# A change to a kernel

A Trainium2 kernel in raw Bass. Each change is traced through the code before it is run; then its result is given, and at the end why.

## The inputs

From the reference program:

~~~python
kernel_name = 'mk_gnn_preln_d1_gnn_r8_358d78'
_drawn_inputs = setup_inputs
def setup_inputs(seed: int=0):
    np.random.seed(seed)
    _w = jnp.asarray
    def _rec_inputs():
        import jax
        import jax.numpy as jnp
        _gk = jax.random.key(seed)
        x = -4.129e-05 + 1 * jax.random.normal(jax.random.fold_in(_gk, 1), (6250, 128), jnp.float32)
        src = jax.random.randint(jax.random.fold_in(_gk, 2), (200000,), 0, 6250, jnp.int32)
        dst = jax.random.randint(jax.random.fold_in(_gk, 3), (200000,), 0, 6250, jnp.int32)
        _o = jnp.argsort(dst, stable=True)
        src = src[_o]
        dst = dst[_o]
        edge_type_16 = jax.random.randint(jax.random.fold_in(_gk, 12), (200000,), 0, 16, jnp.int32)
        return (x, src, dst, edge_type_16)
    x, src, dst, edge_type_16 = _rec_inputs()
    def _L0_gnn_setup():
        import jax, jax.numpy as jnp
        import numpy as np
        N_NODES = 6250
        N_REL = 16
        EMB = 128
        N_BASES = 16
        N_EDGES = 125000
        key = jax.random.key(seed)
        ks = jax.random.split(key, 9)
        src = jax.random.randint(ks[0], (N_EDGES,), 0, N_NODES)
        rel = jax.random.randint(ks[1], (N_EDGES,), 0, N_REL)
        dst = jax.random.randint(ks[2], (N_EDGES,), 0, N_NODES)
        embeddings = jax.random.normal(ks[3], (N_NODES, EMB), dtype=jnp.float32)
        tokeys = jax.random.normal(ks[4], (EMB, EMB), dtype=jnp.float32) / np.sqrt(EMB)
        toqueries = jax.random.normal(ks[5], (EMB, EMB), dtype=jnp.float32) / np.sqrt(EMB)
        relations = jax.random.normal(ks[6], (N_REL, EMB), dtype=jnp.float32)
        comps = jax.random.normal(ks[7], (N_REL, N_BASES), dtype=jnp.float32) / np.sqrt(N_BASES)
        bases_w = jax.random.normal(ks[8], (N_BASES, EMB, EMB), dtype=jnp.float32) / np.sqrt(EMB)
        return {'src': src, 'rel': rel, 'dst': dst, 'embeddings': embeddings, 'tokeys': tokeys, 'toqueries': toqueries, 'relations': relations, 'comps': comps, 'bases_w': bases_w}
    _L0_gnn_all = _L0_gnn_setup()
    _L0_gnn_in = {k: v for k, v in _L0_gnn_all.items() if k in ('tokeys', 'toqueries', 'relations', 'comps', 'bases_w')}
    del _L0_gnn_all
    return {'x': x, 'src': src, 'dst': dst, 'edge_type_16': edge_type_16, 'L0_gnn_tokeys': _L0_gnn_in['tokeys'], 'L0_gnn_toqueries': _L0_gnn_in['toqueries'], 'L0_gnn_relations': _L0_gnn_in['relations'], 'L0_gnn_comps': _L0_gnn_in['comps'], 'L0_gnn_bases_w': _L0_gnn_in['bases_w']}
def setup_inputs(seed=0):
    import zlib
    import numpy as np
    out = dict(_drawn_inputs(seed))
    spreads = {}
    factors = {}
    for name, (base, spread) in spreads.items():
        noise = np.random.default_rng([zlib.crc32(name.encode()), seed]).standard_normal(out[name].shape)
        drawn = base * np.exp(spread * noise) if base else spread * noise
        out[name] = jnp.asarray(drawn.astype(out[name].dtype))
    for name, factor in factors.items():
        out[name] = (out[name] * factor).astype(out[name].dtype)
    return out
~~~

## The kernel

This version passes the check below. Parts that the changes do not touch are left out, as marked.

~~~python
from contextlib import ExitStack
import concourse.bass as bass
from concourse import mybir
from concourse.alu_op_type import AluOpType as ALU
ACT = mybir.ActivationFunctionType
AX = mybir.AxisListType
F32 = mybir.dt.float32
F16 = mybir.dt.float16
BF16 = mybir.dt.bfloat16
I32 = mybir.dt.int32
P = 128
EMB = 128
EPS = 1e-5
def program(nc, x, src, dst, rel, tokeys, toqueries, relations, comps, bases_w, out):
    N = x.shape[0]
    E = src.shape[0]
    R = relations.shape[0]
    NBASE = comps.shape[1]
    assert R == 16 and NBASE == 16 and x.shape[1] == EMB
    NB = -(-N // P)
    LASTN = N - (NB - 1) * P
    EP = 125
    NCOL = E // EP
# ... lines 24 to 43 stand in the diff
        def sem(name):
            return ctx.enter_context(nc.semaphore(name))
        bank = [ctx.enter_context(nc.psum_tensor(f"bank{i}", [P, 512], F32)) for i in range(8)]
        arena = sb("arena", [P, 3 * G * EMB], F32)
        Q = P // NBASE
        bases = arena[:, 0:EMB * EMB // Q].rearrange("p (h j) -> p h j", j=EMB)
        Gbuf = [arena[:, p * G * EMB:(p + 1) * G * EMB].rearrange("p (k i) -> p k i", k=G) for p in range(2)]
        OW = arena[:, 2 * G * EMB:3 * G * EMB].rearrange("p (k n) -> p k n", k=G)
        marks = arena[0:NB, 2 * G * EMB:3 * G * EMB]
        stage = sb("stage", [P, 8192], F32)
# ... lines 54 to 60 stand in the diff
        gen_nloc = stage[0:EP, 0:NCOL]
        gen_rel = stage[0:EP, NCOL:2 * NCOL]
        gen_cnt = stage[:, 4 * NCOL:4 * NCOL + NB * R]
        gen_cnt_half = [gen_cnt[:, k * HALF:(k + 1) * HALF] for k in range(2)]
        gen_w = stage[:, 4 * NCOL + NB * R:4 * NCOL + 2 * NB * R]
# ... lines 66 to 71 left out
        X = sb("X", [P, NB, EMB], F32)
# ... lines 73 to 78 left out
        q2 = sb("q2", [EP, NCOL, 2], F16)
# ... lines 80 to 82 left out
        iotaS = sb("iotaS", [EP, WIN], F16)
        iotaN = sb("iotaN", [P, P], BF16)
        identf = sb("identf", [P, P], F32)
        ident4k = sb("ident4k", [P, P], F16)
        ident16 = sb("ident16", [P, P], F16)
        identb = sb("identb", [P, P], BF16)
# ... lines 89 to 98 stand in the diff
        PAY = [pay_all[0:EP, p, :].rearrange("p (t x b) -> p t x b", t=TC, x=2) for p in range(2)]
        late = pay_all[:, :, :].rearrange("p a b -> p (a b)")
# ... lines 101 to 112 stand in the diff
        relT = sb("relT", [P, R], F32)
        compsT = sb("compsT", [NBASE, R], F32)
        spread = sb("spread", [NBASE, NBASE, P // NBASE], F32)
        QI = sb("QI", [P, 2], I32)
# ... lines 117 to 121 left out
        HT = [sb(f"HT{p}", [P, P], F32) for p in range(2)]
        SO = sb("SO", [P, 2 * P], F32)
        PR = [sb(f"PR{p}", [P, P], F32) for p in range(2)]
        V = sb("V", [P, NB, R], F32)
# ... lines 126 to 132 stand in the diff
        RI = sb("RI", [P, G], I32)
        IDX = [sb(f"IDX{p}", [P, G], I32) for p in range(2)]
        NLI = sb("NLI", [P, 2, G], I32)
        NLF = sb("NLF", [P, G], BF16)
        INV = sb("INV", [P, G], F32)
        RRF = sb("RRF", [P, G], BF16)
# ... lines 139 to 150 left out
        gen_bucket, gen_bw = small[:, 0:NB], small[:, 64:64 + NB]
        gen_r, gen_we = small[:, 128:128 + R], small[:, 160:161]
        gen_node = PR[0][0:EP, :]
        gen_nodeT = HT[0][:, 0:EP]
# ... lines 155 to 162 stand in the diff
            g_sum_mm g_added g_out g_stored""".split()
        s = {n: sem("s_" + n) for n in names}
        zst = [s["zst0"], s["zst1"]]
        rl = [s["rl0"], s["rl1"]]
# ... lines 167 to 170 left out
        def over_t(ap, n):
            return ap.unsqueeze(2).broadcast_to([ap.shape[0], ap.shape[1], n])
        def over_b(ap, n):
            return ap.unsqueeze(1).broadcast_to([ap.shape[0], n, *ap.shape[1:]])
        def pairs(ap):
# ... lines 176 to 185 stand in the diff
        TPB = (5, 6, 7)
        LKB = ((0, 1), (6, 7))
        def run_steps(eng, step, last):
            for i in range(4):
                step(i, i % 2)
            with eng.Fori(2, (NB - 1) // 2) as j:
                step(j * 2, 0)
                step(j * 2 + 1, 1)
            for i in range(NB - 1, last + 1):
                step(i, i % 2)
        def dyn(i):
            return not isinstance(i, int)
        block = ctx.enter_context(nc.Block())
        @block.sync
        def _(sp):
            ev = lambda a: a.rearrange("(p c) -> p c", p=EP)
            for k, a in enumerate((src, dst, rel)):
                sp.dma_start(raw[k][0:EK, :], ev(a)[0:EK, :]).then_inc(s["edges_in"], 16)
                sp.dma_start(raw[k][EK:EP, :], ev(a)[EK:EP, :]).then_inc(s["edges_in"], 16)
            for k in range(4):
                sp.dma_start(X[:, XB[k]:XB[k + 1], :], x[XB[k] * P:XB[k + 1] * P, :].rearrange("(b p) i -> p b i", p=P))\
                    .then_inc(x_in[k], 16)
                if k == 0:
                    sp.dma_start(bases.rearrange("p h j -> p (h j)"), bases_w.rearrange("b (q h) j -> (b q) (h j)", q=Q))\
                        .then_inc(s["bases_in"], 16)
            sp.wait_ge(s["const"], 1)
            LK = LASTN // 16 * 16
            sp.dma_start(X[0:LK, NB - 1, :], x[(NB - 1) * P:(NB - 1) * P + LK, :]).then_inc(x_in[4], 16)
# ... lines 214 to 220 stand in the diff
                sp.dma_start(zr, ZS[par][0:n, :]).then_inc(zst[par], 16)
            LOW = (HOLE - 1) // P // 2
            with sp.Fori(0, LOW) as j:
                store_z(j * 2, 0, 0)
                store_z(j * 2 + 1, 1, 0)
            with sp.Fori(LOW, (NB - 1) // 2) as j:
                store_z(j * 2, 0, 2)
                store_z(j * 2 + 1, 1, 2)
            store_z(NB - 1, 0, 2, LASTN)
            sp.wait_ge(s["scat"], NCH * 16)
# ... lines 231 to 246 stand in the diff
                    bucket(j * 2 + 2, 0)
                    bucket(j * 2 + 3, 1)
                bucket(NB - 1, 0)
                store_out(NB - 2, 1)
                store_out(NB - 1, 0, LASTN)
                sp.wait_ge(ost[0], 16 * ((NB + 1) // 2))
                sp.wait_ge(ost[1], 16 * (NB // 2))
            with sp.If(bad > 0):
                sp.wait_ge(zst[0], 16 * ((NB + 1) // 2))
                sp.wait_ge(zst[1], 16 * (NB // 2))
                for k, a in enumerate((src, dst, rel)):
                    sp.dma_start(raw[k], ev(a)).then_inc(s["g_edges"], 16)
                sp.wait_ge(s["g_out"], 1)
                sp.dma_start(out[0:(NB - 1) * P, :].rearrange("(b p) i -> p b i", p=P), X[:, 0:NB - 1, :])\
                    .then_inc(s["g_stored"], 16)
                sp.dma_start(out[(NB - 1) * P:N, :], X[0:LASTN, NB - 1, :]).then_inc(s["g_stored"], 16)
                sp.wait_ge(s["g_stored"], 32)
        @block.gpsimd
        def _(pool):
# ... lines 266 to 268 left out
            g.drain().then_inc(s["const"], 1)
            g.iota(iotaB[:], [[1, NBP]], base=0, channel_multiplier=0, allow_small_or_imprecise_dtypes=True)
            g.iota(iotaS[:], [[1, WIN]], base=0, channel_multiplier=0, allow_small_or_imprecise_dtypes=True)
            g.iota(iotaN[:], [[1, P]], base=0, channel_multiplier=0, allow_small_or_imprecise_dtypes=True)
            g.memset(identf[:], 0.0)
            g.memset(ident4k[:], 0.0)
            g.memset(ident16[:], 0.0)
            g.memset(identb[:], 0.0)
# ... lines 277 to 282 stand in the diff
            g.memset(epsc[:], EPS)
            g.iota(POSI[:], [[0, 1]], base=0, channel_multiplier=STRIDE)
            g.drain().then_inc(s["const"], 1)
            pool.wait_ge(s["const"], 2)
            g.tensor_copy(POS[:, 0:1], POSI[:])
            for t, fill in ((identf, 1.0), (ident4k, 4096.0), (ident16, 1.0), (identb, 1.0)):
                g.affine_select(out=t[:], in_=t[:], compare_op=ALU.not_equal, fill=fill, base=0,
                                pattern=[[-1, P]], channel_multiplier=1)
            g.affine_select(out=spread[:], in_=spread[:], compare_op=ALU.not_equal, fill=1.0, base=0,
                            pattern=[[1, NBASE], [0, Q]], channel_multiplier=-1)
            g.affine_select(out=before16[:], in_=before16[:], compare_op=ALU.is_gt, fill=0.0, base=0,
# ... lines 294 to 302 stand in the diff
                g.memset(Gbuf[p], 0.0).then_inc(s["marks_sb"], 1)
            def chunk_counts(i, par):
                pool.wait_ge(s["ncount"], i + 1)
                if dyn(i) or i >= 1:
                    pool.wait_ge(s["pos"], i)
                g.tensor_tensor(POS[:, bass.ds(i + 1, 1)], POS[:, bass.ds(i, 1)], COUNT[:, bass.ds(i, 1)], ALU.add)\
                    .then_inc(s["pos"], 1)
            def window_index(i, par):
                if dyn(i) or i >= 2:
                    pool.wait_ge(s["scat"], i * 16 - 16)
                g.tensor_copy(IDXW[par][:], POS[:, bass.ds(i, 1)]).then_inc(s["idxw"], 1)
            def scatter(i, par):
                pool.wait_ge(s["rec_sb"], i + 1)
                pool.wait_ge(s["idxw"], i + 1)
                if dyn(i) or i >= 1:
                    pool.wait_ge(s["scat"], i * 16)
# ... lines 319 to 325 stand in the diff
                if dyn(i) or i >= 2:
                    pool.wait_ge(s["rec_mm"], i - 1)
                g.tensor_tensor(PR[par][:], SO[:, 0:P], SO[:, P:2 * P], ALU.mult).then_inc(s["prod"], 1)
            def step(i, par):
# ... lines 330 to 339 left out
            pool.wait_ge(s["zrow"], 16)
            pool.wait_ge(s["nt_row"], 1)
            bad = pool.value_load(ROWI[0:1, 3 * NB:3 * NB + 1], min_val=0, max_val=16 * NB)
            with pool.If(bad < 1):
                def gather(b, par):
# ... lines 345 to 348 left out
                    pool.sem_inc(s["pool_go"], 1)
# ... lines 350 to 367 left out
            with pool.If(bad > 0):
                with pool.Fori(0, NCOL) as t:
                    pool.wait_ge(s["g_idx"], t + 1)
                    pool.sem_inc(s["pool_go"], 1)
# ... lines 372 to 374 left out
        def _(dve):
            v = nc.vector
            cnt = {}
            def chain(ins, name):
                cnt[name] = cnt.get(name, 0) + 1
                ins.then_inc(s[name], 1)
                dve.wait_ge(s[name], cnt[name])
# ... lines 382 to 390 left out
            chain(v.tensor_scalar(DST, DST, 1, None, ALU.bitwise_and), "edge")
            v.scalar_tensor_tensor(out=B, in0=DST, scalar=BIG, in1=B, op0=ALU.mult, op1=ALU.add).then_inc(s["edges_done"], 1)
            dve.wait_ge(s["const"], 4)
            chain(v.tensor_scalar(QI[:, 1:2], QI[:, 0:1], Q - 1, None, ALU.bitwise_and), "edge")
            chain(v.tensor_copy(stats[:, 0, 0:1], QI[:, 1:2]), "edge")
            chain(v.tensor_scalar(qmask[:], iotaN[:, 0:Q], stats[:, 0, 0:1], None, ALU.is_equal), "edge")
# ... lines 397 to 423 stand in the diff
                v.bn_stats(stats[:, b, :], X[:, b, :]).then_inc(s["stat"], 1)
            for b in range(NB):
                dve.wait_ge(s["stat"], b + 1)
                v.bn_aggr(mv[:, b, :], stats[:, b, :]).then_inc(s["varr"], 1)
            dve.wait_ge(s["stdd"], 1)
            v.reciprocal(rstd[:], std[:]).then_inc(s["ln"], 1)
            dve.wait_ge(s["ln"], 1)
            v.scalar_tensor_tensor(out=shift[:], in0=mv[:, :, 0], scalar=-1.0, in1=rstd[:], op0=ALU.mult, op1=ALU.mult)\
                .then_inc(s["ln"], 1)
            def payload(i, par, k):
                if dyn(i) or i >= 2:
                    dve.wait_ge(s["d_mm"], i - 1)
                half = (hi2, lo2)[k]
                v.tensor_tensor(PAY[par][:, :, k, :].rearrange("p t (c two) -> p t c two", two=2),
# ... lines 438 to 498 stand in the diff
                def records(b):
                    dve.wait_ge(s["rl_t"], b + 1)
                    if dyn(b) or b >= 1:
                        dve.wait_ge(s["dec"], b * 2)
                        dve.wait_ge(s["idx"], b)
                    v.tensor_copy(RI[:], bank[3][:, 0:G]).then_inc(s["ri"], 1)
                def tables(b, par):
# ... lines 506 to 511 left out
                    v.tensor_scalar(INV[:], RI[:], float(SENT), float(R), ALU.is_equal, ALU.mult).then_inc(s["inv"], 1)
# ... lines 513 to 518 left out
                    v.tensor_tensor(RRF[:], NLI[:, 1, :], INV[:], ALU.add).then_inc(s["rrf"], 1)
# ... lines 520 to 545 left out
                def weights(b, par):
                    dve.wait_ge(s["cs"], b + 1)
                    base = 10 * b
# ... lines 549 to 564 left out
                    for h in range(2):
                        half = slice(64 * h, 64 * h + 64)
# ... lines 567 to 683 left out
        def _(act):
# ... lines 685 to 690 left out
            a.copy(KQT[:].rearrange("p x k -> p (x k)"), bank[4][:, 0:256]).then_inc(s["kq_sb"], 1)
            act.wait_ge(s["kq_t"], 2)
            a.copy(relT[:], bank[5][:, 0:R]).then_inc(s["kq_sb"], 1)
            a.copy(compsT[:], bank[5][0:NBASE, 64:64 + R]).then_inc(s["kq_sb"], 1)
            for k, (half, whole, low) in enumerate(((q2, raw[3], 0.0), (hi2, raw[0], -BIG), (lo2, raw[4], -BIG))):
                act.wait_ge(s["edges_done"], k + 1)
                for c in range(2):
                    a.activation(half[:, :, c], whole, ACT.Copy, bias=low).then_inc(s["dup"], 1)
# ... lines 699 to 703 left out
            act.wait_ge(s["varr"], NB)
            act.wait_ge(s["const"], 4)
            a.activation(std[:], mv[:, :, 1], ACT.Sqrt, bias=epsc[:, 0:1]).then_inc(s["stdd"], 1)
            def normalise(i):
                if dyn(i) or i >= 1:
                    act.wait_ge(s["th"], i)
                a.activation(H[:], X[:, bass.ds(i, 1), :].rearrange("p a i -> p (a i)"), ACT.Identity,
                             bias=shift[:, bass.ds(i, 1)], scale=rstd[:, bass.ds(i, 1)]).then_inc(s["h"], 1)
            def relu_ht(i, par):
                act.wait_ge(s["th"], i + 1)
# ... lines 714 to 728 stand in the diff
                    act.wait_ge(s["prod"], i)
                a.copy(SO[:], bank[6][:, 0:2 * P]).then_inc(s["so_sb"], 1)
            def copy_d(i, par):
# ... lines 732 to 743 stand in the diff
                else:
                    a.copy(stats[0:1, 0, 0:1], stats[0:1, 0, 1:2]).then_inc(s["v"], 1)
            def copy_z(i, par):
                for k in range(4):
                    act.wait_ge(s["z_mm"], i * 4 + k + 1)
                    if k == 0 and (dyn(i) or i >= 2):
                        act.wait_ge(zst[par], z_total(i))
                    a.copy(ZS[par][:, k * 512:(k + 1) * 512], bank[4 + k % 2][:, :]).then_inc(s["z_sb"], 1)
            tot = {}
# ... lines 753 to 764 stand in the diff
                if dyn(i) or i + 1 < NB:
# ... lines 766 to 771 stand in the diff
                step(i, i % 2, (i // 2) * 16)
            with act.Fori(2, (NB - 1) // 2) as j:
                step(j * 2, 0, j * 16)
                step(j * 2 + 1, 1, j * 16)
            for i in range(NB - 1, NCH + 2):
                step(i, i % 2, (i // 2) * 16)
            act.wait_ge(s["nt_row"], 1)
            bad = act.value_load(ROWI[0:1, 3 * NB:3 * NB + 1], min_val=0, max_val=16 * NB)
            with act.If(bad < 1):
                def spread_relations(b, par):
# ... lines 782 to 784 left out
                    a.copy(ORD[:], OHR[par][:].unsqueeze(2).broadcast_to([P, G, 4, R])).then_inc(s["ord"], 1)
# ... lines 786 to 802 left out
            with act.If(bad > 0):
                with act.Fori(0, NCOL) as t:
                    act.wait_ge(s["g_turn_mm"], t + 1)
                    a.copy(gen_nodeT, bank[6][:, 0:EP]).then_inc(s["g_turned"], 1)
        @block.tensor
        def _(pe):
            t_ = nc.tensor
            pe.wait_ge(s["const"], 4)
            pe.wait_ge(s["w_in"], 64)
            t_.transpose(bank[4][:, 0:P], wload[:, 0, :], identf[:])
            t_.transpose(bank[4][:, P:2 * P], wload[:, 1, :], identf[:]).then_inc(s["kq_t"], 1)
# ... lines 814 to 821 left out
            for h in range(EMB // Q):
                mm = t_.matmul(bank[h // 4][:, (h % 4) * Q * R:(h % 4 + 1) * Q * R], bases[:, h, :],
                               compsD[:].rearrange("p q r -> p (q r)"), start=(h % 4 == 0), stop=True, skip_group_check=True)
# ... lines 825 to 853 stand in the diff
                    pe.wait_ge(s["so_sb"], i)
                t_.transpose(bank[6][:, 0:P], H[:], identf[:]).then_inc(s["th"], 1)
            def compact(i, par):
                pe.wait_ge(s["ohs"], i + 1)
# ... lines 858 to 870 stand in the diff
                t_.matmul(bank[6][:, 0:P], KQT[:, 0, :], HT[par][:], start=True, stop=True)
                t_.matmul(bank[6][:, P:2 * P], KQT[:, 1, :], HT[par][:], start=True, stop=True)\
                    .then_inc(s["so_mm"], 1)
            def messages(i, par):
                for k in range(4):
                    if dyn(i) or i >= 1 or k >= 2:
                        pe.wait_ge(s["z_sb"], i * 4 + k - 1)
                    t_.matmul(bank[4 + k % 2][:, :], HT[par][:], WT[:, 4 * k:4 * k + 4, :].rearrange("p r i -> p (r i)"),
                              start=True, stop=True).then_inc(s["z_mm"], 1)
            def records(i, par):
                pe.wait_ge(s["d_sb"], i + 1)
                if dyn(i) or i >= 1:
                    pe.wait_ge(s["rec_sb"], i)
                    pe.wait_ge(s["v"], i)
# ... lines 885 to 909 stand in the diff
            t_.matmul(bank[3][0:1, 3 * NB:3 * NB + 1], NT[:, 4:5], upto16[:, NB - 1:NB], start=True, stop=True)\
                .then_inc(s["nt_mm"], 1)
            pe.wait_ge(s["nt_row"], 1)
            bad = pe.value_load(ROWI[0:1, 3 * NB:3 * NB + 1], min_val=0, max_val=16 * NB)
            with pe.If(bad < 1):
                def turn_records(b, par, rl_total):
# ... lines 916 to 920 left out
                    pe.sem_inc(s["pe_go"], 1)
                    t_.transpose(bank[3][:, 0:G], RL[par][:], identf[0:G, 0:G]).then_inc(s["rl_t"], 1)
                def tables(b, par):
# ... lines 924 to 927 left out
                    for k in range(9):
                        n = min(8, G - k // 2 * 8)
                        mm = t_.matmul(bank[k % 2][0:n * R, :],
# ... lines 931 to 933 left out
                    mm.then_inc(s["cnt"], 1)
# ... lines 935 to 937 left out
                    for k in range(G // 2):
                        mm = t_.transpose(bank[TPB[k // 8]][:, :].bitcast(BF16)[:, k % 8 * P:(k % 8 + 1) * P],
# ... lines 940 to 949 left out
                def lookups(b):
                    pe.wait_ge(s["oht"], b * 3 + 3)
                    pe.wait_ge(s["bd"], b * 2 + 2)
                    for k in range(5):
                        if k >= 2:
                            pe.wait_ge(s["ow"], b * 9 + 2 * k - 2)
                        for m in range(4 if k < 4 else 2):
                            mm = t_.matmul(bank[LKB[k % 2][m // 2]][:, m % 2 * 2 * P:(m % 2 + 1) * 2 * P], ORT[:, 4 * k + m, :],
# ... lines 958 to 960 left out
                def aggregate(b, par):
# ... lines 962 to 966 left out
                    for k in range(G):
                        mm = t_.matmul(bank[2][:, 0:EMB], OW[:, k, :], Gbuf[par][:, k, :],
# ... lines 969 to 988 left out
            with pe.If(bad > 0):
                with pe.Fori(0, NCOL) as t:
                    pe.wait_ge(s["g_mask"], t * 4 + 4)
                    pe.wait_ge(s["g_counted"], t * 2 + 2)
                    for k in range(2):
                        mm = t_.matmul(bank[k][:, 0:HALF], gen_node, gen_br_flat[:, k * HALF:(k + 1) * HALF],
# ... lines 995 to 997 left out
                with pe.Fori(0, NCOL) as t:
# ... lines 999 to 1001 left out
                    for k in range(2):
                        mm = t_.matmul(bank[k][0:EP, 0:HALF], gen_nodeT, gen_w[:, k * HALF:(k + 1) * HALF],
# ... lines 1004 to 1028 left out
~~~

## The check

Each version is built for the chip and then run in the instruction-level simulator with its race detector on. The run must end, and the outputs must be finite and agree with the reference within bounds. A version can fail by a data race, a semaphore race, a deadlock, NaN or inf, wrong values, a read of memory that it has not written, or a refusal by the build. The simulator fills memory that was never written with NaN and refuses most reads of bytes that still belong to an earlier tile. The race detector takes semaphore waits and drains, with what follows from them, as order. Queue order serves between TensorE's matmuls and transposes, except in the row-tile case below; on another engine it does not order a compute instruction's write after an earlier compute instruction's read, whatever the distance. It also counts as data races, when nothing orders them, two engines on one PSUM bank and 32-partition quadrant, reads included; two matmuls from different row tiles of one tiling mode into one bank and quadrant; and two Pool instructions in which different Q7 cores both read or both write the same 16 partitions, the cores being counted from each operand's start partition. A wait on an engine's compute instruction covers its earlier compute instructions. Most reads of SBUF or PSUM bytes last written under another tensor's name are refused, padding included.

## Change 1, to the kernel above

~~~diff
--- before.py
+++ after.py
@@ -24,20 +24,26 @@
     TC = 32
     NCH = NCOL // TC
     assert E == EP * NCOL and NCOL == NCH * TC
-    WIN = 128
+    WIN = 80
     G = 36
     BCAP = G * P
     STRIDE = 2 * BCAP
     FLOOR = 32
-    NREC = NB * STRIDE + -(-E // P) * P + P
     BIG = 2048.0
     NBP = NB + NB % 2
+    NS = 2 * NBP
+    HC = TC // 2
+    GW = 8
+    NG = HC // GW
+    NREC = NS * STRIDE + P * WIN
     HOLE = int(2 * BIG) + 1
     SENT = HOLE << 11
     ZROWS = max(N, HOLE + 1) * R + 2 * R
     EK = EP // 16 * 16
     Z = nc.dram_tensor("Z_messages", (ZROWS, EMB), F32, kind="Internal").ap()
     stream = nc.dram_tensor("bucket_streams", (NREC // P, P), F32, kind="Internal").ap()
+    flat = stream.rearrange("(o a) p -> o (a p)", o=1)
+    by_window = stream.rearrange("a p -> (a p)").rearrange("(a w) -> a w", w=WIN)
     with ExitStack() as ctx:
         def sb(name, shape, dt):
             return ctx.enter_context(nc.sbuf_tensor(name, shape, dt))
@@ -54,7 +60,7 @@
         raw = [stage[0:EP, k * NCOL:(k + 1) * NCOL].bitcast(I32) for k in range(5)]
         ZS = [stage[:, p * 2048:(p + 1) * 2048] for p in range(2)]
         OHS = [stage[0:EP, 4096 + p * 2048:4096 + (p + 1) * 2048].bitcast(F16)
-               .rearrange("p (t s) -> p t s", s=WIN) for p in range(2)]
+               [:, 0:TC * WIN].rearrange("p (t s) -> p t s", s=WIN) for p in range(2)]
         OHN = [stage[:, p * G * 64:(p + 1) * G * 64].bitcast(BF16).rearrange("p (k n) -> p k n", k=G) for p in range(2)]
         HALF = NB * R // 2
         GCH = -(-NB * EMB // 512)
@@ -89,10 +95,11 @@
         before16 = sb("before16", [EP, EP], F16)
         ones16 = sb("ones16", [EP, 1], F16)
         OHB = [sb(f"OHB{p}", [EP, TC, NBP], F16) for p in range(2)]
-        TREE = [sb(f"TREE{p}", [EP, TC - 1, NBP], F16) for p in range(2)]
-        PFS = sb("PFS", [EP, TC, NBP], F16)
+        S8 = sb("S8", [EP, NG, NS], F16)
+        BT = [sb(f"BT{p}", [EP, 2, NG, NBP], F16) for p in range(2)]
+        LOC2 = sb("LOC2", [EP, NCOL, 2], F16)
         M = sb("M", [EP, TC, NBP], F16)
-        COUNT = sb("COUNT", [NB, NCH], F32)
+        COUNT = sb("COUNT", [NS, NCH], F32)
         RK16 = sb("RK16", [EP, TC], F16)
         RK2 = sb("RK2", [EP, TC, 2], F16)
         pay_all = sb("pay_all", [P, 2, TC * 2 * NBP], F16)
@@ -101,12 +108,15 @@
         ORT = late[:, 0:G // 2 * P].bitcast(BF16).rearrange("p (k e) -> p k e", e=P)
         BD = late[:, G // 2 * P:G // 2 * P + 2 * P].bitcast(BF16).rearrange("p (t n) -> p t n", t=2)
         own8 = late[:, G // 2 * P + 2 * P:G // 2 * P + 2 * P + 16 * P].bitcast(F32).rearrange("p (t n) -> p t n", t=8)
-        DS = [sb(f"DS{p}", [P, 2 * NBP], F16) for p in range(2)]
-        REC = [sb(f"REC{p}", [NB, WIN], F32) for p in range(2)]
-        POS = sb("POS", [NB, NCH + 1], F32)
-        POSI = sb("POSI", [NB, 1], I32)
-        MX = sb("MX", [NB, 1], F32)
-        IDXW = [sb(f"IDXW{p}", [NB, 1], I32) for p in range(2)]
+        same = [pay_all[0:EP, p, 0:2 * NCOL // GW * (GW - 1)] for p in range(2)]
+        DS = [sb(f"DS{p}", [WIN, 2 * NS], F16) for p in range(2)]
+        REC = [sb(f"REC{p}", [NS, WIN], F32) for p in range(2)]
+        POS = sb("POS", [NS, NCH + 1], F32)
+        POSI = sb("POSI", [NS, 1], I32)
+        MX = sb("MX", [NS, 1], F32)
+        ENDS = sb("ENDS", [NS, 2], F32)
+        both = sb("both", [NS, NB], F32)
+        IDXW = [sb(f"IDXW{p}", [NS, 1], I32) for p in range(2)]
         wload = sb("wload", [P, 2, EMB], F32)
         rload = sb("rload", [R, EMB + NBASE], F32)
         KQT = sb("KQT", [P, 2, EMB], F32)
@@ -126,7 +136,7 @@
         zrow = sb("zrow", [2 * R, EMB], F32)
         NT = sb("NT", [NB, 6], F32)
         NTI = sb("NTI", [NB, 2], I32)
-        ROWI = sb("ROWI", [1, 3 * NB + 1], I32)
+        ROWI = sb("ROWI", [1, 4 * NB + 1], I32)
         upto16 = sb("upto16", [NB, NB], F32)
         PARI = sb("PARI", [NB, 2], I32)
         RL = [sb(f"RL{p}", [G, P], F32) for p in range(2)]
@@ -155,8 +165,8 @@
         gen_rows = SO[0:EP, 0:EMB]
         gen_idx = RI[0:EP, 0:1]
         names = """const x_in0 x_in1 x_in2 x_in3 x_in4 w_in bases_in edges_in kq_t kq_sb wt_mm wt_sb comps_d edge edges_done
-            dup stat varr stdd ln ohb tree pf pfread ncount own fold m_sum rk ohs idxw mx pos pay d_mm d_sb rec_mm rec_sb scat
-            h th ht so_mm so_sb prod z_mm z_sb zst0 zst1 zrow v nt nt_mm nt_row marks_sb marks_st
+            dup loc stat varr stdd ln ohb s8 s8_sb bt bt_sb ncount own fold half m_sum rk ohs idxw mx pos pay d_mm d_sb rec_mm rec_sb scat
+            h th ht so_mm so_sb prod z_mm z_sb zst0 zst1 zrow v ends ends_mm nt nt_mm nt_row join sp_go marks_sb marks_st
             rl0 rl1 rl_t ri dec nlf idx inv rrf ohn ohr ord vr cnt cm cx cs masks x3 w w3 bd tp oht lk ow gat0 gat1 acc o ost0 ost1
             pool_go pe_go iota_p
             g_edges g_prep g_mask g_cnt_mm g_counted g_idx g_rows g_turn_mm g_turned g_lk g_own g_msg
@@ -176,10 +186,10 @@
             return ap.rearrange("p (c two) -> p c two", two=2)
         def over_pairs(ap, n):
             return ap.unsqueeze(2).broadcast_to([ap.shape[0], ap.shape[1], n, 2])
-        PT = TC // 4
-        PIECES = [(2, 2 * NBP), (1, 0), (7, 0), (0, 0)]
-        NCOUNT = bank[2][0:NB, 508:509]
-        S2, S4, S8, S16, ALL = 0, 16, 24, 28, 30
+        NCOUNT = bank[7][0:NS, 0:1]
+        S8M = bank[0][0:EP, 0:NG * NS]
+        BTM = bank[1][0:EP, 0:NG * NS]
+        DM = bank[2][0:WIN, 0:2 * NS]
         iotaP = bank[4][:, 0:P]
         CNT = bank[3][:, 64:64 + P]
         VT = bank[3][:, 64 + P:64 + 2 * P]
@@ -214,7 +224,7 @@
             sp.dma_start(X[LK:LASTN, NB - 1, :], x[(NB - 1) * P + LK:N, :]).then_inc(x_in[4], 16)
             sp.dma_start(Z[(HOLE - 1) * R:(HOLE + 1) * R, :], zrow[:, :]).then_inc(s["zrow"], 16)
             sp.wait_ge(s["marks_sb"], 1)
-            sp.dma_start(stream[0:NB * STRIDE // P, :].rearrange("(b s) p -> b (s p)", s=STRIDE // P)[:, 0:G * P], marks).then_inc(s["marks_st"], 16)
+            sp.dma_start(stream[NBP * STRIDE // P:(NBP + NB) * STRIDE // P, :].rearrange("(b s) p -> b (s p)", s=STRIDE // P)[:, 0:G * P], marks).then_inc(s["marks_st"], 16)
             def store_z(i, par, skip, n=P):
                 sp.wait_ge(s["z_sb"], i * 4 + 4)
                 zr = Z[bass.ds(i * (P * R) + skip * R, n * R), :].rearrange("(p r) i -> p (r i)", r=R)
@@ -231,16 +241,25 @@
             sp.wait_ge(s["nt_row"], 1)
             bad = sp.value_load(ROWI[0:1, 3 * NB:3 * NB + 1], min_val=0, max_val=16 * NB)
             with sp.If(bad < 1):
+                def join_halves(b):
+                    end = sp.value_load(ROWI[0:1, bass.ds(b + 3 * NB + 1, 1)], min_val=0, max_val=NB * STRIDE + BCAP)
+                    sp.dma_start(flat[:, bass.ds(end, BCAP)], flat[:, bass.ds((b + NBP) * STRIDE, BCAP)]).then_inc(s["join"], 16)
                 def bucket(b, par):
                     if dyn(b) or b < NB:
+                        sp.wait_ge(s["join"], b * 16 + 16)
+                        sp.sem_inc(s["sp_go"], 1)
+                        if dyn(b) or b + 1 < NB:
+                            join_halves(b + 1)
                         if dyn(b) or b >= 2:
                             sp.wait_ge(s["rl_t"], b - 1)
+                            sp.sem_inc(s["sp_go"], 1)
                         sp.dma_start(RL[par][:, :], stream[bass.ds(b * (STRIDE // P), G), :]).then_inc(rl[par], 16)
                     if dyn(b) or b >= 2:
                         store_out(b - 2, par)
                 def store_out(b, par, n=P):
                     sp.wait_ge(s["o"], b + 1)
                     sp.dma_start(out[bass.ds(b * P, n), :], O[par][0:n, :]).then_inc(ost[par], 16)
+                join_halves(0)
                 bucket(0, 0)
                 bucket(1, 1)
                 with sp.Fori(0, (NB - 1) // 2 - 1) as j:
@@ -277,6 +296,7 @@
             g.memset(before16[:], 1.0)
             g.memset(ones16[:], 1.0)
             g.memset(upto16[:], 16.0)
+            g.memset(both[:], 0.0)
             g.memset(spread[:], 0.0)
             g.iota(QI[:, 0:1], [[0, 1]], base=0, channel_multiplier=1)
             g.iota(PARI[:, 0:1], [[0, 1]], base=0, channel_multiplier=1)
@@ -294,9 +314,12 @@
                             pattern=[[1, EP]], channel_multiplier=-1)
             g.affine_select(out=upto16[:], in_=upto16[:], compare_op=ALU.is_ge, fill=0.0, base=0,
                             pattern=[[1, NB]], channel_multiplier=-1)
+            g.affine_select(out=both[:], in_=both[:], compare_op=ALU.not_equal, fill=1.0, base=0,
+                            pattern=[[-1, NB]], channel_multiplier=1)
             g.drain().then_inc(s["const"], 1)
             pool.wait_ge(s["const"], 3)
-            pool.sem_inc(s["const"], 1)
+            g.affine_select(out=both[:], in_=both[:], compare_op=ALU.not_equal, fill=1.0, base=-NBP,
+                            pattern=[[-1, NB]], channel_multiplier=1).then_inc(s["const"], 1)
             g.memset(marks, float(SENT)).then_inc(s["marks_sb"], 1)
             pool.wait_ge(s["wt_mm"], 4)
             for p in range(2):
@@ -319,7 +342,7 @@
                 else:
                     pool.wait_ge(s["marks_st"], 16)
                 pool.sem_inc(s["pool_go"], 1)
-                g.indirect_dma_start(stream, bass.IndirectOffsetOnAxis(IDXW[par][:, 0:1], 1), REC[par][:], None)\
+                g.indirect_dma_start(by_window, bass.IndirectOffsetOnAxis(IDXW[par][:, 0:1], 1), REC[par][:], None)\
                     .then_inc(s["scat"], 16)
             def key_query(i, par):
                 pool.wait_ge(s["so_sb"], i + 1)
@@ -397,27 +420,32 @@
             dve.wait_ge(s["kq_t"], 3)
             chain(v.tensor_copy(compsB[:], bank[5][:, 128:128 + R]), "edge")
             v.tensor_tensor(compsD[:], over_t(qmask[:], R), over_b(compsB[:], Q), ALU.mult).then_inc(s["comps_d"], 1)
-            NODES = ((S2, 16), (S4, 8), (S8, 4), (S16, 2), (ALL, 1))
             def bucket_onehot(i, par):
                 if dyn(i) or i >= 2:
-                    dve.wait_ge(s["m_sum"], i - 1)
-                    dve.wait_ge(s["pf"], i * 4 - 4)
+                    dve.wait_ge(s["own"], i - 1)
+                    dve.wait_ge(s["pay"], i * 2 - 2)
+                    dve.wait_ge(s["s8"], i - 1)
                 v.tensor_tensor(OHB[par][:].rearrange("p t (c two) -> p t c two", two=2), over_b(pairs(iotaB[:]), TC),
                                 over_pairs(q2[:, bass.ds(i * TC, TC), :], NBP // 2), ALU.is_equal).then_inc(s["ohb"], 1)
-                dve.wait_ge(s["ohb"], i + 1)
-                halves = OHB[par][:].rearrange("p (u two) b -> p two u b", two=2)
-                v.tensor_tensor(TREE[par][:, S2:S2 + 16, :], halves[:, 0, :, :], halves[:, 1, :, :], ALU.add)\
-                    .then_inc(s["tree"], 1)
-            def tree_level(i, par, k):
-                (c0, m), (d0, n) = NODES[k - 1:k + 1]
-                halves = TREE[par][:, c0:c0 + m, :].rearrange("p (u two) b -> p two u b", two=2)
-                dve.wait_ge(s["tree"], i * 5 + k)
-                v.tensor_tensor(TREE[par][:, d0:d0 + n, :], halves[:, 0, :, :], halves[:, 1, :, :], ALU.add)\
-                    .then_inc(s["tree"], 1)
             dve.wait_ge(s["dup"], 2)
             bucket_onehot(0, 0)
-            for k in range(1, 5):
-                tree_level(0, 0, k)
+            by_group = lambda ap: ap.rearrange("p (g j) two -> p g j two", j=GW)
+            q_group, local = by_group(q2[:]), by_group(LOC2[:])
+            v.memset(local[:, :, 0, :], 0.0).then_inc(s["loc"], 1)
+            v.tensor_tensor(local[:, :, 1:GW, :], q_group[:, :, 1:GW, :], q_group[:, :, 0:GW - 1, :], ALU.is_equal)\
+                .then_inc(s["loc"], 1)
+            def equal_at(d):
+                return same[d % 2][:, 0:2 * NCOL // GW * (GW - d)].rearrange("p (g j two) -> p g j two", j=GW - d, two=2)
+            for d in range(2, GW + 1):
+                if d < GW:
+                    if d >= 4:
+                        dve.wait_ge(s["loc"], 2 * d - 3)
+                    v.tensor_tensor(equal_at(d), q_group[:, :, d:GW, :], q_group[:, :, 0:GW - d, :], ALU.is_equal)\
+                        .then_inc(s["loc"], 1)
+                if d > 2:
+                    dve.wait_ge(s["loc"], 2 * d - 3)
+                    v.tensor_tensor(local[:, :, d - 1:GW, :], local[:, :, d - 1:GW, :], equal_at(d - 1), ALU.add)\
+                        .then_inc(s["loc"], 1)
             for b in range(NB):
                 if b in XB:
                     dve.wait_ge(x_in[XB.index(b)], 16 if b < NB - 1 else 32)
@@ -438,61 +466,75 @@
                                 OHB[par][:].rearrange("p t (c two) -> p t c two", two=2),
                                 over_pairs(half[:, bass.ds(i * TC, TC), :], NBP // 2), ALU.mult).then_inc(s["pay"], 1)
             def own_prefix(i, par):
-                dve.wait_ge(s["pfread"], i * 4 + 4)
+                dve.wait_ge(s["bt_sb"], i + 1)
                 if dyn(i) or i >= 1:
                     dve.wait_ge(s["m_sum"], i)
-                v.tensor_tensor(M[:], PFS[:], OHB[par][:], ALU.mult).then_inc(s["own"], 1)
+                by_eight = lambda ap: ap.rearrange("p (g j) b -> p g j b", j=GW)
+                v.tensor_tensor(by_eight(M[:]), by_eight(OHB[par][:]),
+                                BT[par][:].rearrange("p h g b -> p (h g) b").unsqueeze(2).broadcast_to([EP, 2 * NG, GW, NBP]),
+                                ALU.mult).then_inc(s["own"], 1)
             def fold(i):
                 dve.wait_ge(s["own"], i + 1)
                 v.tensor_tensor(M[:, :, 24:48], M[:, :, 0:24], M[:, :, 24:48], ALU.add).then_inc(s["fold"], 1)
-            def ranks(i, par):
+            def fold_again(i):
                 dve.wait_ge(s["fold"], i + 1)
+                v.tensor_tensor(M[:, :, 36:48], M[:, :, 24:36], M[:, :, 36:48], ALU.add).then_inc(s["half"], 1)
+            def offsets(i):
+                dve.wait_ge(s["half"], i + 1)
+                if dyn(i) or i >= 1:
+                    dve.wait_ge(s["rk"], i)
+                with nc.allow_low_precision("whole numbers"):
+                    v.tensor_reduce(RK16[:], M[:, :, 36:NBP], AX.X, ALU.add).then_inc(s["m_sum"], 1)
+            def ranks(i):
+                dve.wait_ge(s["m_sum"], i + 1)
                 if dyn(i) or i >= 1:
                     dve.wait_ge(s["ohs"], i)
-                with nc.allow_low_precision("whole numbers"):
-                    v.tensor_reduce(RK16[:], M[:, :, 24:NBP], AX.X, ALU.add).then_inc(s["m_sum"], 1)
-                dve.wait_ge(s["m_sum"], i + 1)
-                v.tensor_copy(RK2[:], RK16[:].unsqueeze(2).broadcast_to([EP, TC, 2])).then_inc(s["rk"], 1)
+                v.tensor_tensor(RK2[:], RK16[:].unsqueeze(2).broadcast_to([EP, TC, 2]), LOC2[:, bass.ds(i * TC, TC), :],
+                                ALU.add).then_inc(s["rk"], 1)
+            def rank_onehot(i, par):
                 dve.wait_ge(s["rk"], i + 1)
                 if dyn(i) or i >= 2:
                     dve.wait_ge(s["d_mm"], i - 1)
                 v.tensor_tensor(OHS[par].rearrange("p t (c two) -> p t c two", two=2), over_b(pairs(iotaS[:]), TC),
                                 over_pairs(RK2[:], WIN // 2), ALU.is_equal).then_inc(s["ohs"], 1)
             def step(i, par):
-                ahead = dyn(i) or i + 1 < NCH
-                if dyn(i) or i < NCH:
-                    if ahead:
-                        bucket_onehot(i + 1, 1 - par)
+                now, past = dyn(i) or i < NCH, dyn(i) or 1 <= i <= NCH
+                if dyn(i) or i + 1 < NCH:
+                    bucket_onehot(i + 1, 1 - par)
+                if now:
+                    own_prefix(i, par)
+                if past:
+                    ranks(i - 1)
+                if now:
+                    fold(i)
+                if past:
+                    rank_onehot(i - 1, 1 - par)
+                if now:
+                    fold_again(i)
                     payload(i, par, 0)
-                    if ahead:
-                        tree_level(i + 1, 1 - par, 1)
                     payload(i, par, 1)
-                    if ahead:
-                        tree_level(i + 1, 1 - par, 2)
-                    own_prefix(i, par)
-                    if ahead:
-                        tree_level(i + 1, 1 - par, 3)
-                    fold(i)
-                    if ahead:
-                        tree_level(i + 1, 1 - par, 4)
-                    ranks(i, par)
+                    offsets(i)
             dve.wait_ge(s["dup"], 6)
-            run_steps(dve, step, NCH + 1)
+            dve.wait_ge(s["loc"], 2 * GW - 2)
+            run_steps(dve, step, NCH)
             dve.wait_ge(s["pos"], NCH)
             v.tensor_reduce(MX[:], COUNT[:], AX.X, ALU.max).then_inc(s["mx"], 1)
+            v.tensor_tensor(ENDS[:, 0:1], POS[:, NCH:NCH + 1], POS[:, 0:1], ALU.subtract).then_inc(s["ends"], 1)
             dve.wait_ge(s["mx"], 1)
-            chain(v.tensor_tensor(NT[:, 0:1], POS[:, NCH:NCH + 1], POS[:, 0:1], ALU.subtract), "nt")
+            v.tensor_scalar(ENDS[:, 1:2], MX[:], float(WIN), None, ALU.is_gt).then_inc(s["ends"], 1)
+            dve.wait_ge(s["ends_mm"], 1)
+            chain(v.tensor_copy(NT[:, 0:1], bank[0][0:NB, 0:1]), "nt")
+            chain(v.tensor_scalar(NT[:, 4:5], bank[0][0:NB, 1:2], 1.0, None, ALU.min), "nt")
             chain(v.tensor_scalar(NTI[:, 0:1], NT[:, 0:1], float(P - 1), None, ALU.add), "nt")
             chain(v.tensor_scalar(NTI[:, 1:2], NTI[:, 0:1], 7, None, ALU.logical_shift_right), "nt")
             chain(v.tensor_scalar(NT[:, 1:2], NTI[:, 1:2], float(FLOOR), None, ALU.max), "nt")
             chain(v.tensor_scalar(PARI[:, 1:2], PARI[:, 0:1], 1, None, ALU.bitwise_and), "nt")
             chain(v.tensor_tensor(NT[:, 3:4], NT[:, 1:2], PARI[:, 1:2], ALU.mult), "nt")
             chain(v.tensor_tensor(NT[:, 2:3], NT[:, 1:2], NT[:, 3:4], ALU.subtract), "nt")
-            chain(v.tensor_scalar(NT[:, 4:5], MX[:], float(WIN), None, ALU.is_gt), "nt")
             chain(v.tensor_scalar(NT[:, 5:6], NT[:, 0:1], float(BCAP), None, ALU.is_ge), "nt")
             chain(v.tensor_tensor(NT[:, 4:5], NT[:, 4:5], NT[:, 5:6], ALU.max), "nt")
             dve.wait_ge(s["nt_mm"], 1)
-            v.tensor_copy(ROWI[:], bank[3][0:1, 0:3 * NB + 1]).then_inc(s["nt_row"], 1)
+            v.tensor_copy(ROWI[:], bank[3][0:1, 0:4 * NB + 1]).then_inc(s["nt_row"], 1)
             dve.wait_ge(s["nt_row"], 1)
             bad = dve.value_load(ROWI[0:1, 3 * NB:3 * NB + 1], min_val=0, max_val=16 * NB)
             with dve.If(bad < 1):
@@ -714,15 +756,18 @@
                 if dyn(i) or i >= 2:
                     act.wait_ge(s["z_mm"], i * 4 - 4)
                 a.activation(HT[par][:], bank[6][:, 0:P], ACT.Relu).then_inc(s["ht"], 1)
+            def copy_sums(i):
+                act.wait_ge(s["s8"], i + 1)
+                if dyn(i) or i >= 1:
+                    act.wait_ge(s["bt"], i)
+                a.copy(S8[:].rearrange("p g s -> p (g s)"), S8M).then_inc(s["s8_sb"], 1)
             def copy_prefix(i, par):
-                for k, (pb, c0) in enumerate(PIECES):
-                    act.wait_ge(s["pf"], i * 4 + k + 1)
-                    if k == 0:
-                        a.copy(COUNT[:, bass.ds(i, 1)], NCOUNT).then_inc(s["ncount"], 1)
-                        if dyn(i) or i >= 1:
-                            act.wait_ge(s["own"], i)
-                    a.copy(PFS[:, PT * k:PT * k + PT, :].rearrange("p t b -> p (t b)"), bank[pb][0:EP, c0:c0 + PT * NBP])\
-                        .then_inc(s["pfread"], 1)
+                act.wait_ge(s["bt"], i + 1)
+                if dyn(i) or i >= 2:
+                    act.wait_ge(s["own"], i - 1)
+                a.copy(BT[par][:].rearrange("p h g b -> p g h b"), BTM.rearrange("p (g h b) -> p g h b", g=NG, h=2))\
+                    .then_inc(s["bt_sb"], 1)
+                a.copy(COUNT[:, bass.ds(i, 1)], NCOUNT).then_inc(s["ncount"], 1)
             def copy_so(i):
                 act.wait_ge(s["so_mm"], i + 1)
                 if dyn(i) or i >= 1:
@@ -732,12 +777,13 @@
                 act.wait_ge(s["d_mm"], i + 1)
                 if dyn(i) or i >= 2:
                     act.wait_ge(s["rec_mm"], i - 1)
-                a.copy(DS[par][:], bank[2][:, 0:2 * NBP]).then_inc(s["d_sb"], 1)
+                a.copy(DS[par][:].rearrange("p (x h b) -> p h x b", x=2, h=2), DM.rearrange("p (h x b) -> p h x b", x=2, h=2))\
+                    .then_inc(s["d_sb"], 1)
             def copy_rec(i, par):
                 act.wait_ge(s["rec_mm"], i + 1)
                 if dyn(i) or i >= 2:
                     act.wait_ge(s["scat"], i * 16 - 16)
-                a.activation(REC[par][:], bank[3][0:NB, 0:WIN], ACT.Copy, bias=BIG * 4097).then_inc(s["rec_sb"], 1)
+                a.activation(REC[par][:], bank[3][0:NS, 0:WIN], ACT.Copy, bias=BIG * 4097).then_inc(s["rec_sb"], 1)
                 if dyn(i) or i < NB:
                     a.activation(V[:, bass.ds(i, 1), :].rearrange("p a r -> p (a r)"), bank[3][:, 256:256 + R],
                                  ACT.Exp, scale=1.0 / EMB).then_inc(s["v"], 1)
@@ -753,12 +799,15 @@
             z_total = lambda i: tot["z"]
             def step(i, par, zt):
                 tot["z"] = zt
-                if dyn(i) or i < NCH:
-                    copy_prefix(i, par)
+                ahead = dyn(i) or i + 1 < NCH
                 if dyn(i) or i < NB:
                     relu_ht(i, par)
+                if ahead:
+                    copy_sums(i + 1)
                 if dyn(i) or 1 <= i <= NCH:
                     copy_d(i - 1, 1 - par)
+                if ahead:
+                    copy_prefix(i + 1, 1 - par)
                 if dyn(i) or i < NB:
                     copy_so(i)
                     copy_z(i, par)
@@ -766,6 +815,8 @@
                     normalise(i + 1)
                 if dyn(i) or 2 <= i:
                     copy_rec(i - 2, par)
+            copy_sums(0)
+            copy_prefix(0, 0)
             act.wait_ge(s["ln"], 2)
             normalise(0)
             for i in range(4):
@@ -825,29 +876,27 @@
                 if h % 4 == 3:
                     mm.then_inc(s["wt_mm"], 1)
             pe.wait_ge(s["wt_sb"], 16)
-            def prefix(i, par):
-                pe.wait_ge(s["tree"], i * 5 + 5)
+            eye = ident16[0:EP, 0:EP]
+            def sums(i, par):
+                pe.wait_ge(s["ohb"], i + 1)
+                if dyn(i) or i >= 1:
+                    pe.wait_ge(s["s8_sb"], i)
+                for j in range(GW):
+                    mm = t_.matmul(S8M, eye, OHB[par][:].rearrange("p (h g j) b -> p j g h b", h=2, g=NG)[:, j, :, :, :],
+                                   start=(j == 0), stop=(j == GW - 1))
+                mm.then_inc(s["s8"], 1)
+            def prefix(i):
+                pe.wait_ge(s["s8_sb"], i + 1)
                 if dyn(i) or i >= 1:
                     pe.wait_ge(s["ncount"], i)
-                if dyn(i) or i >= 2:
-                    pe.wait_ge(s["d_sb"], i - 1)
-                t_.matmul(NCOUNT, TREE[par][:, ALL, 0:NB], ones16[:], start=True, stop=True)
-                tree, eye = TREE[par], ident16[0:EP, 0:EP]
-                for k, (pb, c0) in enumerate(PIECES):
-                    if dyn(i) or i >= 1:
-                        pe.wait_ge(s["pfread"], i * 4 - 3 + k)
-                    o = bank[pb][0:EP, c0:c0 + PT * NBP]
-                    t_.matmul(o, before16[:], over_b(tree[:, ALL, :], PT), start=True, stop=False)
-                    for node in ((), (S8,), (S16,), (S16, S8 + 2))[k]:
-                        t_.matmul(o, eye, over_b(tree[:, node, :], PT), start=False, stop=False)
-                    at = o.rearrange("p (t b) -> p t b", b=NBP)
-                    t_.matmul(at[:, 4:8, :], eye, over_b(tree[:, S4 + 2 * k, :], 4), start=False, stop=False)
-                    t_.matmul(at.rearrange("p (g j) b -> p g j b", j=4)[:, :, 2:4, :], eye,
-                              tree[:, S2 + 4 * k:S2 + 4 * k + 4, :].rearrange("p (g two) b -> p g two b", two=2)[:, :, 0, :]
-                              .unsqueeze(2).broadcast_to([EP, 2, 2, NBP]), start=False, stop=False)
-                    t_.matmul(at.rearrange("p (u two) b -> p u two b", two=2)[:, :, 1, :], eye,
-                              OHB[par][:, PT * k:PT * k + PT, :].rearrange("p (u two) b -> p u two b", two=2)[:, :, 0, :],
-                              start=False, stop=True).then_inc(s["pf"], 1)
+                    pe.wait_ge(s["bt_sb"], i)
+                for k in range(NG):
+                    t_.matmul(NCOUNT, S8[:, k, :], ones16[:], start=(k == 0), stop=(k == NG - 1))
+                for k in range(NG):
+                    t_.matmul(BTM, before16[:], over_b(S8[:, k, :], NG), start=(k == 0), stop=False)
+                for k in range(1, NG):
+                    mm = t_.matmul(BTM[:, k * NS:(k + 1) * NS], eye, S8[:, k - 1, :], start=False, stop=(k == NG - 1))
+                mm.then_inc(s["bt"], 1)
             def transpose_h(i):
                 pe.wait_ge(s["h"], i + 1)
                 if dyn(i) or i >= 1:
@@ -858,13 +907,11 @@
                 pe.wait_ge(s["pay"], i * 2 + 2)
                 if dyn(i) or i >= 1:
                     pe.wait_ge(s["d_sb"], i)
-                if dyn(i) or i + 1 < NCH:
-                    pe.wait_ge(s["pfread"], i * 4 + 5)
-                    pe.wait_ge(s["ncount"], i + 2)
                 for t in range(TC):
-                    mm = t_.matmul(bank[2][:, 0:2 * NBP], OHS[par][:, t, :],
+                    h = t // HC
+                    mm = t_.matmul(DM[:, h * NS:(h + 1) * NS], OHS[par][:, t, :],
                                    PAY[par][:, t, :, :].rearrange("p x b -> p (x b)"),
-                                   start=(t == 0), stop=(t == TC - 1))
+                                   start=(t % HC == 0), stop=(t % HC == HC - 1))
                 mm.then_inc(s["d_mm"], 1)
             def keys_queries(i, par):
                 pe.wait_ge(s["ht"], i + 1)
@@ -885,25 +932,35 @@
                 if dyn(i) or i < NB:
                     pe.wait_ge(s["prod"], i + 1)
                     t_.matmul(bank[3][:, 256:256 + R], PR[par][:], relT[:], start=True, stop=True)
-                t_.matmul(bank[3][0:NB, 0:WIN], DS[par][:, 0:NB], ident4k[:], start=True, stop=False)
-                t_.matmul(bank[3][0:NB, 0:WIN], DS[par][:, NBP:NBP + NB], ident16[:], start=False, stop=True)\
+                t_.matmul(bank[3][0:NS, 0:WIN], DS[par][:, 0:NS], ident4k[0:WIN, 0:WIN], start=True, stop=False)
+                t_.matmul(bank[3][0:NS, 0:WIN], DS[par][:, NS:2 * NS], ident16[0:WIN, 0:WIN], start=False, stop=True)\
                     .then_inc(s["rec_mm"], 1)
             def step(i, par):
-                if dyn(i) or i < NCH:
-                    prefix(i, par)
+                ahead = dyn(i) or i + 1 < NCH
                 if dyn(i) or i < NB:
                     transpose_h(i)
+                if ahead:
+                    sums(i + 1, 1 - par)
                 if dyn(i) or 1 <= i <= NCH:
                     compact(i - 1, 1 - par)
                 if dyn(i) or i < NB:
                     keys_queries(i, par)
+                if ahead:
+                    prefix(i + 1)
+                if dyn(i) or i < NB:
                     messages(i, par)
                 if dyn(i) or 2 <= i:
                     records(i - 2, par)
+            sums(0, 0)
+            prefix(0)
             run_steps(pe, step, NCH + 1)
+            pe.wait_ge(s["s8_sb"], NCH)
+            pe.wait_ge(s["ends"], 2)
+            t_.matmul(bank[0][0:NB, 0:2], both[:], ENDS[:], start=True, stop=True).then_inc(s["ends_mm"], 1)
             pe.wait_ge(s["rec_sb"], NCH)
             pe.wait_ge(s["v"], NCH)
             pe.wait_ge(s["nt"], 10)
+            t_.transpose(bank[3][0:1, 3 * NB + 1:4 * NB + 1], POS[0:NB, NCH:NCH + 1], identf[0:NB, 0:NB])
             t_.matmul(bank[3][0:1, 0:NB], NT[:, 1:2], identf[0:NB, 0:NB], start=True, stop=True)
             for p in range(2):
                 t_.matmul(bank[3][0:1, (1 + p) * NB:(2 + p) * NB], NT[:, 2 + p:3 + p], upto16[:], start=True, stop=True)
~~~

### Trace

1. Hunks in order.
 - WIN 128→80; new NS=100, HC=16, GW=8, NG=2; NREC=100·9216+10240=931840; views `flat` and `by_window` of `stream`; OHS cut to TC*WIN.
 - TREE and PFS go; S8, BT, LOC2, ENDS, `both`, `same` arrive; COUNT, POS, REC, DS, IDXW resized; ROWI 197 wide.
 - Semaphores loc, s8, s8_sb, bt, bt_sb, half, ends, ends_mm, join, sp_go; banks 0, 1, 2, 7.
 - SP: marks move to rows from NBP; `join_halves`. Pool: `both`, scatter through `by_window`.
 - DVE: local ranks, prefix product, two folds, ranks one step later, final totals.
 - ACT: copy_sums, copy_prefix, copy_d reorder. PE: sums, prefix, compact in halves, records, ends matmul, POS transpose.

2. Constants. N=6250 gives NB=49, NBP=50, NCH=50, STRIDE=9216, BCAP=4608. 931840/128=7280 and 931840/80=11648, both whole. SBUF per partition: TREE and PFS free 9400 B; LOC2 6400, BT 800, S8 400 and small items stay below that, so the total shrinks.

3. Do the sums compute the right counts? The rhs `"p (h g j) b -> p j g h b"` at j gives [125,2,2,50], 200 columns ordered g,h,b. Eight matmuls sum each group of eight into bank 0. S8[:,k,:] is then (h b), 100 wide. NCOUNT adds k=0,1 over partitions: [100,1]. BTM adds `before16` times both groups to both g blocks, then S8[:,0,:] into columns 100:200. That is earlier partitions plus the earlier group of the same half. Counts stay exact in fp16. Only the upper half of BTM carries a stop; the Trainium skill gives `last_mm` no effect on the hardware bits, and the replaced loop likewise stopped only its odd columns. The first matmul covers all 200 columns.

4. Is LOC2 right and ordered? loc: memset 1, distance one 2, eq(2) 3, eq(3) 4, wait 3, add 5. At d=4, wait 5 protects same[0], eq(4) is 6, wait 5 covers eq(3), add 7. At d=7, wait 11, eq 12, add 13. At d=8, wait 13 covers eq(7), add 14. Final wait 2*GW-2=14 agrees. Slices: d-1=2 gives local 2:8, six entries, and equal_at(2) has six; at 7, one and one. `same` needs 400·6=2400 at d=2 within 2800, inside a 3200 row of the same tensor `pay_all`. Payload writes come after wait 14. q2 is complete at dup 2.

5. DVE reuse. `bucket_onehot(j)` waits own j-1, pay 2j-2, s8 j-1: all three readers of OHB from j-2. M waits m_sum i; RK16 waits rk i; RK2 waits ohs i; OHS for k waits d_mm k-1, so compact(k-2) is done. Fold leaves 24:50, the second fold leaves 36:50, and the reduction reads 36:50. No column is dropped. BT's four (h g) rows match t=16h+8g+j.

6. PE/ACT reuse. sums(i) waits s8_sb i before bank 0; copy_sums(i) waits bt i before S8; prefix(i) waits s8_sb i+1, ncount i and bt_sb i for banks 7 and 1; copy_prefix(j) waits own j-1 for BT. compact waits d_sb i for bank 2. Its removed pfread and ncount waits served pieces sharing bank 2; NCOUNT is now in bank 7. The second half's start at t=16 clears bits for the bank, not data, and the first half is finished by then. `wt_sb` 16 precedes sums(0,0).

7. Does the pipeline lock? Trip 0: DVE makes ohb 2, waits bt_sb 1, which ACT gives before the loop after s8 and bt 1. PE: transpose 0, sums(1), keys, prefix(1) after copy_sums(1). ACT then takes copy_prefix(1), copy_so, copy_z while PE runs messages. Trip 1: DVE own_prefix(1) has bt_sb 2, rank_onehot(0) gives ohs 1, compact(0) gives d_mm 1, ACT copy_d(0), then prefix(2), copy_prefix(2). Trip 20: sums(21) needs ohb 22, whose onehot needs own 20, pay 40 and s8 20, all from trip 19 or earlier. Trip 49: no ahead work. DVE trip 50 does ranks(49) and onehot with 1-par=1, the parity of 49; PE and ACT run to 51. No cycle appears. The Pool step order is left out, but it is unchanged, and ncount arrives earlier than before.

8. Compact layout. DM is (h x b); the copy writes DS as (x h b). records takes DS[:,0:100] with ident4k[0:80,0:80] and the rest with ident16, output [100,80] into bank 3, REC [100,80]. An empty slot becomes 2048·4097=SENT. Is 80 too narrow? If the buckets follow the sorted ids, at most about three partitions share one, near 48 per half; if random, the mean is 41 with deviation about 6. A larger count raises the flag and takes the general path, so it would not give wrong values.

9. Stream memory. Scatter rows are 9216 apart, the last at 99·9216+80, inside. Marks cover 4608 words of each second half, and scatter 0 waits marks_st 16. The first halves have no marks: is any word read there unwritten? Scatter fills up to end, join writes end..end+4608, and RL reads 4608 words from the bucket start: all written. The join ends below (b+1)·9216, as the total is under 4608. The source tail is SENT.

10. Join order. The Trainium skill's DMA page says that two DMAs through one engine are not ordered, so a wait is required. `sp.wait_ge(s["scat"], NCH * 16)` precedes joins; bucket b waits join 16b+16 before its RL read, and join b+1 is issued only afterwards, so no later increment can fill that count. Join b+1 touches other words than RL b. The loop's last odd bucket, 47, issues join 48; bucket 48 waits 784.

11. Totals. `both` has ones at p=n and p=n+50; its last affine_select runs after const 3 and increments const to 4, which PE awaits. ends reaches 2; PE waits s8_sb 50 before reusing bank 0; DVE waits ends_mm. The nt chain counts ten, matching `wait_ge(s["nt"], 10)`. The POS transpose lands in columns 148:197 of bank 3, and POS is ordered by pos 50 through nt. ROWI copies 197 columns, and join reads up to 196-1=195+0, that is 3·49+1+48=196 as the final index; the corrected index 196 is within 197. The largest end is under 456192.

12. Weighing. Widths, counts and orders agree throughout. The riskiest new access is the RL read of first-half words without marks, closed by the join wait and the 4608-word copy. The residual risk is the builder's treatment of the dynamic loads and of the 4-D operand against a 2-D output. The forecast is a pass.

Verdict before the run: it passes the check (chance of passing: 82 in 100).

### Result

The version passed the check. It also gave the right result on a Trainium2 chip.

## Why change 1 passed

A near version failed with a semaphore race:

~~~text
SemaphoreRace: SP (I-183) waits for semaphore $160 s_join >= 16, which can be met by SP (I-169) (incremented it to 16) and also by SP (I-181) (incremented it to 32): on hardware the wait may pass after either.
~~~

From that version to this one:

~~~diff
--- before.py
+++ after.py
@@ -246,9 +246,9 @@
                     sp.dma_start(flat[:, bass.ds(end, BCAP)], flat[:, bass.ds((b + NBP) * STRIDE, BCAP)]).then_inc(s["join"], 16)
                 def bucket(b, par):
-                    if dyn(b) or b + 1 < NB:
-                        join_halves(b + 1)
                     if dyn(b) or b < NB:
                         sp.wait_ge(s["join"], b * 16 + 16)
                         sp.sem_inc(s["sp_go"], 1)
+                        if dyn(b) or b + 1 < NB:
+                            join_halves(b + 1)
                         if dyn(b) or b >= 2:
                             sp.wait_ge(s["rl_t"], b - 1)
~~~

The easiest place to break is the shared semaphore `s["join"]`. All 49 joins add 16 to it, and `bucket` reads a stream only after its own join has landed.

Here `sp.wait_ge(s["join"], b * 16 + 16)` comes first, and `join_halves(b + 1)` is issued only after it. At b = 0 only join 0 is in flight, so 16 means join 0. Bucket 47 issues join 48, and bucket 48 waits for 784 = 48·16 + 16.

In the near version, `join_halves(b + 1)` stood above that wait. Joins 0 and 1 could then be in flight together. The message names the wait >= 16 (I-183) and two increments that can meet it, I-169 (to 16) and I-181 (to 32). I-169 is likely join 0 and I-181 join 1.

The deciding rule is in the message and on the Trainium skill's DMA page. A DMA's 16 arrives as separate engine completions, and two DMAs in flight on one semaphore can fill each other's count. Bucket 0 could then be read before its second half was in place.

The first halves hold no marks. They are safe because the join writes `BCAP` = 4608 words from `end` on, and the `RL` read takes 36·128 = 4608 words from the bucket start.

The trace in hindsight. The forecast was right. Step 10 decided it: it found that join b+1 follows the wait for 16b+16, "so no later increment can fill that count", which is exactly the near version's fault. Step 9 closed the unmarked first halves.

One intermediate in step 11 is false: "join reads up to 196-1=195+0". The index is 48 + 3·49 + 1 = 196, which the step then reaches, and 196 fits in the 197 columns.

Step 7 used an unprinted Pool step order, and step 8 argued conditionally because the bucket preparation is left out. The result settles the doubts of step 12: the builder accepted the dynamic loads and the 4-D operand against a 2-D output.

To carry over. When a change prefetches the next DMA on a semaphore that the current DMA also uses, check that the wait for the current one precedes the issue of the next, or that the next is otherwise ordered after the current one's completion; if neither holds, both can fill the awaited count.
